# A change to a kernel

A Trainium2 kernel in raw Bass for eight cores. Each change is traced through the code before it is run; then its result is given, and at the end why.

## The inputs

From the reference program:

~~~python
kernel_name = 'mk_recurrent_d1_jaxref_2048_8c30a0'
def setup_inputs(seed: int = 0):
    np.random.seed(seed)
    _w = jnp.asarray
    def _L0_attn_setup():
        import jax, jax.numpy as jnp
        import numpy as np
        B, S, H, D = (2, 4096, 16, 128)
        HID = H * D
        C = 128
        EPS = 1e-06
        key = jax.random.key(seed)
        ks = jax.random.split(key, 9)
        sc = 0.02
        w = lambda k: jax.random.normal(k, (HID, HID), jnp.float32) * sc
        return {'x': jax.random.normal(ks[0], (B, S, HID), jnp.float32), 'Wq': w(ks[1]), 'bq': jnp.zeros((HID,), jnp.float32), 'Wk': w(ks[2]), 'bk': jnp.zeros((HID,), jnp.float32), 'Wv': w(ks[3]), 'bv': jnp.zeros((HID,), jnp.float32), 'Wo': w(ks[4]), 'bo': jnp.zeros((HID,), jnp.float32)}
    _L0_attn_in = _L0_attn_setup()
    def _L0_ffn_setup():
        import jax, jax.numpy as jnp
        import numpy as np
        EPS = 1e-05
        key = jax.random.key(seed)
        k1, k2 = jax.random.split(key)
        B, S, D_IN, D_OUT = (8, 2048, 2048, 2048)
        x = jax.random.normal(k1, (B, S, D_IN), dtype=jnp.float32)
        W = jax.random.normal(k2, (D_IN, D_OUT), dtype=jnp.float32)
        ln_w = jnp.ones((D_IN,), dtype=jnp.float32)
        ln_b = jnp.zeros((D_IN,), dtype=jnp.float32)
        return {'x': x, 'W': W, 'ln_w': ln_w, 'ln_b': ln_b}
    _L0_ffn_in = _L0_ffn_setup()
    _d = {
        "L0_attn_x": _L0_attn_in["x"],
        "L0_attn_Wq": _L0_attn_in["Wq"],
        "L0_attn_bq": _L0_attn_in["bq"],
        "L0_attn_Wk": _L0_attn_in["Wk"],
        "L0_attn_bk": _L0_attn_in["bk"],
        "L0_attn_Wv": _L0_attn_in["Wv"],
        "L0_attn_bv": _L0_attn_in["bv"],
        "L0_attn_Wo": _L0_attn_in["Wo"],
        "L0_attn_bo": _L0_attn_in["bo"],
        "L0_ffn_W": _L0_ffn_in["W"],
        "L0_ffn_ln_w": _L0_ffn_in["ln_w"],
        "L0_ffn_ln_b": _L0_ffn_in["ln_b"],
    }
    _x0 = _d["L0_attn_x"]
    _d["L0_attn_x"] = jax.random.normal(jax.random.fold_in(jax.random.key(seed), 1), (8, 4096, 2048), dtype=_x0.dtype)
    del _x0
    return _d
~~~

## The kernel

This version passes the check below. Parts that the changes do not touch are left out, as marked.

~~~python
import numpy as np
import ml_dtypes
from contextlib import ExitStack
import concourse.bass as bass
import concourse.mybir as mybir
from concourse.bass_utils import run_bass_kernel_spmd
F32 = mybir.dt.float32
BF16 = mybir.dt.bfloat16
AF = mybir.ActivationFunctionType
ALU = mybir.AluOpType
AX = mybir.AxisListType.X
S = 4096
D = 2048
H = 16
T = 1024
NP = S // T
NT = D // 128
MT = T // 128
EPS_LN = 1e-5
EPS_AT = 1e-6
N_CORES = 8
NG = 160
QK0 = 32
FO0 = 96
NCHUNK = 20
LAST_SLOT = 69
NB = 3
VP = 258
VM = H // 2 * VP
HC = 129
SCALE_SLOT = 18
def tern_slot(hb):
    return 21 + 2 * hb
TERN_AT = {tern_slot(hb): hb for hb in range(32)}
C_AT = {tern_slot(8 * n + 7) + 2: n for n in range(4)}
B_AT = {tern_slot(8 * n + 7) + 3: n for n in range(4)}
def abs_step(a):
    return 16 + 2 * a if a < 8 else QK0 + 2 * (a - 8) + 1
ABS_AT = {abs_step(a): a for a in range(16)}
def ln_step(p, m):
    if p == 0:
        return 122 + 4 * m
    return 5 + 6 * m if m < 4 else 108 + 12 * (m - 4)
LN_AT = [{ln_step(p, m): (p + 1) * MT + m for m in range(MT)} if p + 1 < NP else {}
         for p in range(NP)]
def x_step(p, m):
    return ln_step(p, m) - (5 if p == 0 or m < 4 else 6 if m == 4 else 10)
X_AT = [{x_step(p, m): (p + 1) * MT + m for m in range(MT)} if p + 1 < NP else {}
        for p in range(NP)]
def of_fo(i):
    n, m = divmod(i - FO0, 16)
    return n, m % 8, m >= 8
def turn_of_banks():
    turn = []
    for g in range(NP * NG):
        turn.append(("g", g))
        t = g - QK0
        if t == SCALE_SLOT:
            turn.append(("scale", 0))
        if t in C_AT:
            turn.append(("c", C_AT[t]))
        if t in B_AT:
            turn.append(("b", B_AT[t]))
    return turn
TURN = turn_of_banks()
PLACE = {what: k for k, what in enumerate(TURN)}
def v_ones_col(h):
    return h // 2 * VP + h % 2 * 129
def unit(p, h, s):
    return (p * H + h) * 2 + s
def slot_units(t):
    hh, r = divmod(t - 1, 4)
    def head(h, s):
        return (h, s) if 0 <= h < H else None
    if r == 0:
        return head(hh - 2, 1), head(hh - 1, 0), None
    if r == 1:
        return None, None, head(hh - 1, 0)
    if r == 2:
        return head(hh - 1, 0), head(hh - 1, 1), None
    return None, None, head(hh - 1, 1)
def build_nc():
    nc = bass.Bass("TRN2", target_bir_lowering=False, dynamic_dma_scratch_size=8192)
    x_in = nc.dram_tensor("x", [S, D], F32, kind="ExternalInput")
    y_out = nc.dram_tensor("y", [S, D], F32, kind="ExternalOutput")
    wv_in = nc.dram_tensor("w_v", [4, 128, 8192], F32, kind="ExternalInput")
    wqk_in = nc.dram_tensor("w_qk", [8, 128, 8192], F32, kind="ExternalInput")
    wo_in = nc.dram_tensor("w_o", [4, 128, 8192], F32, kind="ExternalInput")
    wf_in = nc.dram_tensor("w_f", [4, 128, 8192], F32, kind="ExternalInput")
    bq_in = nc.dram_tensor("b_q", [128, NT], F32, kind="ExternalInput")
    bk_in = nc.dram_tensor("b_k", [128, NT], F32, kind="ExternalInput")
    bv_in = nc.dram_tensor("b_v", [128, D], F32, kind="ExternalInput")
    bo_in = nc.dram_tensor("b_o", [128, D], F32, kind="ExternalInput")
    lnw_in = nc.dram_tensor("lnw", [128, NT], F32, kind="ExternalInput")
    lnb_in = nc.dram_tensor("lnb", [128, NT], F32, kind="ExternalInput")
    identb_in = nc.dram_tensor("identb", [128, 128], BF16, kind="ExternalInput")
    maskb_in = nc.dram_tensor("maskb", [128, 128], BF16, kind="ExternalInput")
    wscf = nc.dram_tensor("wscf", [4, 128, 8192], BF16, kind="Internal")
    with ExitStack() as ctx:
        e_ = ctx.enter_context
        def sb(name, shape, dt, cx=None):
            return (cx or ctx).enter_context(nc.sbuf_tensor(name, shape, dt))
# ... lines 103 to 131 left out
        with ExitStack() as cx:
# ... lines 133 to 143 left out
            with ExitStack() as cy:
                xln = [sb(f"xln{i}", [128, D], F32, cy) for i in range(2)]
                xn = [sb(f"xn{i}", [128, D], BF16, cy) for i in range(2)]
                big = [sb(f"big{i}", [128, MT * VM], BF16, cy) for i in range(2)]
                with ExitStack() as cz:
# ... lines 149 to 154 left out
        pj = [e_(nc.psum_tensor(f"pj{i}", [128, 512], F32)) for i in range(NB)]
        px = [e_(nc.psum_tensor(f"px{i}", [128, 512], F32)) for i in range(2)]
        pa = e_(nc.psum_tensor("pa", [128, 512], F32))
        po = e_(nc.psum_tensor("po", [128, 512], F32))
        pz = e_(nc.psum_tensor("pz", [128, 512], F32))
        pxt = [t.ap().bitcast(BF16) for t in px]
        ptr = pxt + [t.ap().bitcast(BF16) for t in (pa, po)]
        def sem(name):
            return e_(nc.semaphore(name))
# ... lines 164 to 166 left out
        s_x = [sem(f"x{i}") for i in range(4)]
        s_xt = [sem(f"xt{i}") for i in range(2)]
        s_xr = [sem(f"xr{i}") for i in range(4)]
        s_ys = [sem(f"ys{i}") for i in range(4)]
# ... lines 171 to 176 left out
        s_scl = sem("scl")
        s_tr = sem("tr")
        s_cmm = sem("cmm")
        s_bmm = sem("bmm")
# ... lines 181 to 187 left out
        s_wp = sem("wp")
        s_xc = sem("xc")
        s_c3 = sem("c3")
        s_cb = sem("cb")
# ... lines 192 to 207 left out
        s_bn = sem("bn")
        s_xn = sem("xn")
        s_ter = sem("ter")
        s_wsum = sem("wsum")
        s_thr = sem("thr")
        INI_ALL = 5 * 16
        def xbuf(p):
            return big[(2 * p) % 3]
        def vbuf(p):
            return big[(2 * p + 1) % 3]
        def outs(p, h, s):
            return bass.AP(vbuf(p), s * 4 * VM + h * 128,
                           [[MT * VM, 128], [VM, 4], [1, 128]])
        def kv_out(u, j):
            if j < 3:
                return px[u % 2][:, j * HC:(j + 1) * HC]
            return pz[:, u % 2 * HC:(u % 2 + 1) * HC]
        def o_out(j):
            if j < 3:
                return po[:, j * HC:(j + 1) * HC]
            return pz[:, 2 * HC:3 * HC]
        def blocks(ap):
            return ap.rearrange("p (j c) -> p j c", c=128)
        block = e_(nc.Block())
        @block.sync
        def _(sync):
            def load_first(m):
                if m >= 4:
                    sync.wait_ge(s_xn, m - 3)
                sync.dma_start(out=xfirst[m % 4][:, :],
                               in_=x_in[m * 128:(m + 1) * 128, :]
                               ).then_inc(s_x[m % 4], 16)
            def load_x(g):
                p, m = divmod(g, MT)
                if m == (0 if p == 1 else 4):
                    sync.wait_ge(s_nrm, p * 32)
                    for b in range(4):
                        sync.wait_ge(s_ot[b], 16 * 8 * p)
                sync.wait_ge(s_xn, g - 1)
                sync.dma_start(out=xln[g % 2][:, :],
                               in_=x_in[g * 128:(g + 1) * 128, :]
                               ).then_inc(s_x[g % 2], 16)
            def transpose_x(g):
                p, m = divmod(g, MT)
                if m == 0:
                    sync.wait_ge(s_mm, (p - 1) * NG)
                sync.wait_ge(s_xn, g + 1)
                sync.dma_start_transpose(
                    out=xbuf(p)[:, 0:NT * T].rearrange(
                        "p (i t) -> p i t", t=T)[:, :, m * 128:(m + 1) * 128],
                    in_=xn[g % 2][:, :]).then_inc(s_xt[g % 2], 16)
            def load_bias(p, e):
                k = p * 8 + e
                if 2 <= e < 6:
                    sync.wait_ge(s_vev, p * 32 + (e - 1) * 8)
                elif e >= 6:
                    sync.wait_ge(s_oev, p * 32 + (e - 5) * 8)
                elif p > 0:
                    sync.wait_ge(s_oev, (p - 1) * 32 + (e + 3) * 8)
                src = (bv_in, bo_in)[e // 4]
                n = e % 4
                sync.dma_start(
                    out=brow[k % 2][:, :],
                    in_=src[:, n * 512:(n + 1) * 512]
                    ).then_inc(s_br[k % 2], 16)
            def transpose_k(u, p, h, s):
                sync.wait_ge(s_kq, p * 64 + h * 4 + 2 + s + 1)
                if u >= 4:
                    sync.wait_ge(s_kv, u - 3)
                sync.dma_start_transpose(out=blocks(ktok[u % 4][:, :]),
                                         in_=kh[h % 2][:, s * 512:(s + 1) * 512]
                                         ).then_inc(s_kt[u % 4], 16)
            def transpose_out(u, p, h, s):
                sync.wait_ge(s_nrm, u + 1)
                sync.dma_start_transpose(out=outs(p, h, s), in_=otok[u % 4][:, :]
                                         ).then_inc(s_ot[u % 4], 16)
            def load_piece(k):
                n, q = divmod(k % 16, 4)
                if k < 2:
                    sync.wait_ge(s_xn, MT)
                elif k < 18:
                    sync.wait_ge(s_abs, k - 1)
                else:
                    sync.wait_ge(s_wst[k % 2], 16 * ((k - 16) // 2))
                sync.dma_start(out=stg[k % 2][:, :],
                               in_=wf_in[n, :, q * D:(q + 1) * D]
                               ).then_inc(s_stg[k % 2], 16)
            def store_piece(b):
                n, q = divmod(b, 4)
                sync.wait_ge(s_wp, 2 * b + 2)
                sync.dma_start(out=wscf[n, :, q * D:(q + 1) * D],
                               in_=wpr[b % 2][:, 0:D]
                               ).then_inc(s_wst[b % 2], 16)
            def ternary(i):
                t = i - QK0
                if i == 13:
                    sync.wait_ge(s_mm, 12)
                    load_piece(0)
                    load_piece(1)
                if i - 1 in ABS_AT:
                    load_piece(ABS_AT[i - 1] + 2)
                if t - 1 in TERN_AT and TERN_AT[t - 1] % 2 == 1:
                    store_piece(TERN_AT[t - 1] // 2)
                if t - 2 in TERN_AT and TERN_AT[t - 2] % 2 == 1:
                    b = TERN_AT[t - 2] // 2
                    if b < 14:
                        load_piece(b + 18)
            load_first(0)
            load_first(1)
            load_bias(0, 0)
            sync.wait_ge(s_w[0][1], 16)
            load_first(2)
            sync.wait_ge(s_w[0][2], 16)
            load_first(3)
            load_bias(0, 1)
            for m in range(4, MT):
                load_first(m)
            for p in range(NP):
                for i in range(NG):
                    if QK0 <= i <= QK0 + LAST_SLOT:
                        t = i - QK0
                        z = slot_units(t)[0]
                        if z:
                            transpose_out(unit(p, *z), p, *z)
                        if i < FO0 and t % 4 >= 2:
                            transpose_k(unit(p, t // 4, t % 2), p, t // 4, t % 2)
                    if p == 0:
                        ternary(i)
                    if i in (8, 16, 24, 32):
                        load_bias(p, i // 8 + 1)
                    if i in X_AT[p]:
                        load_x(X_AT[p][i])
                    if i - 2 in LN_AT[p] and p > 0:
                        transpose_x(LN_AT[p][i - 2])
                    if i < FO0:
                        continue
                    n, m, o = of_fo(i)
                    if o and m == 7:
                        if n < 2:
                            load_bias(p, 6 + n)
                        elif p + 1 < NP:
                            load_bias(p + 1, n - 2)
        @block.gpsimd
        def _(gpsimd):
            def load_chunk(c):
                p, ci = divmod(c, NCHUNK)
                sl = c % 3
                if c >= 3:
                    gpsimd.wait_ge(s_mm, 8 * (c - 2))
                if ci < 4:
                    src = wv_in[ci, :, :]
                elif ci < 12:
                    src = wqk_in[ci - 4, :, :]
                elif ci % 2 == 0:
                    n = (ci - 12) // 2
                    src = wscf[n, :, :]
                    if p == 0:
                        gpsimd.wait_ge(s_wst[0], 16 * (2 * n + 2))
                        gpsimd.wait_ge(s_wst[1], 16 * (2 * n + 2))
                else:
                    src = wo_in[(ci - 12) // 2, :, :]
                for j in range(4):
                    gpsimd.dma_start(out=ring[sl][:, j * D:(j + 1) * D],
                                     in_=src[:, j * D:(j + 1) * D]
                                     ).then_inc(s_w[sl][j], 16)
            def store_y(k):
                pn, m = divmod(k, 8)
                p, n = divmod(pn, 4)
                g = p * MT + m
                gpsimd.wait_ge(s_yd, k + 1)
                gpsimd.dma_start(
                    out=y_out[g * 128:(g + 1) * 128, n * 512:(n + 1) * 512],
                    in_=xy[k % 4][:, :]).then_inc(s_ys[k % 4], 16)
# ... lines 381 to 385 left out
            for p in range(NP):
                for i in range(NG):
                    c = p * NCHUNK + (i + 1) // 8 + 2
                    if i % 8 == 7 and c < NP * NCHUNK:
                        load_chunk(c)
                    k = p * NG + i - 1
                    if k > FO0 and (k % NG == NG - 1 or i - 1 >= FO0):
                        n, m, o = of_fo(k % NG)
                        if o:
# ... lines 395 to 399 left out
        def _(scalar):
            chain = 0
            def chained(i):
                nonlocal chain
                chain += 1
                i.then_inc(s_aseq, 1)
                scalar.wait_ge(s_aseq, chain)
            def ln_rs(g):
                i = g % 2
                p, m = divmod(g, MT)
                r2c = (p % 2) * MT + m
                scalar.wait_ge(s_bn, g + 1)
                chained(scalar.activation(lst[i][:, 0:1], mv[i][:, 1:2], AF.Ln,
                                          bias=eps_ln[:, :]))
                scalar.activation(lst[i][:, 1:2], lst[i][:, 0:1], AF.Exp, scale=-0.5
                                  ).then_inc(s_r, 1)
                chained(scalar.activation(lst[i][:, 2:3], lst[i][:, 0:1], AF.Exp,
                                          scale=-1.0))
                chained(scalar.activation(lst[i][:, 3:4], mv[i][:, 1:2], AF.Ln,
                                          bias=eps_ln[:, :], scale=lst[i][:, 2:3]))
                scalar.activation(r2[:, r2c:r2c + 1], lst[i][:, 3:4], AF.Exp,
                                  scale=-0.5).then_inc(s_r2, 1)
            def evict_qk(p, t):
                h, r = divmod(t, 4)
                j = p * 64 + t
                b = (bq, bk)[r // 2]
                scalar.wait_ge(s_mm, p * NG + QK0 + t + 1)
                bank = pj[PLACE["g", p * NG + QK0 + t] % NB]
                if j >= 2:
                    scalar.wait_ge(s_kq, j - 1)
                if p > 0 and t < 2:
                    scalar.wait_ge(s_yd, p * 32)
                scalar.activation(ee[j % 2][:, :], bank[:, :], AF.Exp,
                                  bias=b[:, h:h + 1])
                scalar.activation(er[j % 2][:, :], bank[:, :], AF.Relu,
                                  bias=b[:, h:h + 1]).then_inc(s_evq, 1)
            def state_first(u, h):
                if u % 2 == 1:
                    scalar.wait_ge(s_st, u)
                elif u >= 32:
                    scalar.wait_ge(s_st, u - 30)
                if u >= 2:
                    scalar.wait_ge(s_out, u - 1)
                scalar.copy(kvb[u % 2][:, 0:HC], state[:, h * HC:(h + 1) * HC]
                            ).then_inc(s_s0, 1)
            def state_rest(u):
                scalar.wait_ge(s_ch, u + 1)
                scalar.copy(kvb[u % 2][:, HC:4 * HC], ch[:, :]).then_inc(s_s13, 1)
            def attention(p, t):
                _, a, kv = slot_units(t)
                if a:
                    state_first(unit(p, *a), a[0])
                if kv:
                    state_rest(unit(p, *kv))
            def silu(p, n, m):
                j = (p * 4 + n) * 8 + m
                scalar.wait_ge(s_fev, j + 1)
                if j >= 8:
                    scalar.wait_ge(s_yd, j - 7)
                scalar.activation(sg[m][:, :], tf[j % 2][:, :], AF.Silu
                                  ).then_inc(s_silu, 1)
            def abs_piece(a):
                scalar.wait_ge(s_stg[a % 2], 16 * (a // 2 + 1))
                scalar.activation(stg[a % 2][:, :], stg[a % 2][:, :], AF.Abs,
                                  accum_out=wstat[:, a:a + 1]).then_inc(s_abs, 1)
            def weigh_piece(hb):
                b = hb // 2
                scalar.wait_ge(s_ter, hb + 1)
                for i in range(2):
                    c0 = (hb % 2) * 1024 + i * 512
                    k = (2 * hb + i) % 16
                    last = scalar.activation(
                        wpr[b % 2][:, c0:c0 + 512],
                        tern[b % 4][:, c0:c0 + 512], AF.Copy, scale=lnw[:, k:k + 1])
                last.then_inc(s_wp, 1)
            def ternary(i):
                t = i - QK0
                if i in ABS_AT:
                    abs_piece(ABS_AT[i])
                if t - 1 in TERN_AT:
                    weigh_piece(TERN_AT[t - 1])
                if t in C_AT:
                    n = C_AT[t]
                    scalar.wait_ge(s_cmm, n + 1)
                    if n > 0:
                        scalar.wait_ge(s_bmm, n)
                    scalar.copy(c3[0:3, :], pj[PLACE["c", n] % NB][0:3, :]
                                ).then_inc(s_c3, 1)
                if t in B_AT:
                    n = B_AT[t]
                    scalar.wait_ge(s_bmm, n + 1)
                    scalar.copy(c_b[:, n * 512:(n + 1) * 512],
                                pj[PLACE["b", n] % NB][:, :]).then_inc(s_cb, 1)
            def load_xr(p, n, m):
                k = (p * 4 + n) * 8 + m
                if k >= 4:
                    scalar.wait_ge(s_ys[k % 4], 16 * (k // 4))
                g = p * MT + m
                scalar.dma_start(out=xy[k % 4][:, :],
                               in_=x_in[g * 128:(g + 1) * 128, n * 512:(n + 1) * 512]
                               ).then_inc(s_xr[k % 4], 16)
            def copy_x(m):
                p = m // MT
                for half in range(2):
                    scalar.wait_ge(s_tr, 2 * m + half + 1)
                    last = scalar.copy(
                        xbuf(p)[:, 0:NT * T].rearrange("p (i t) -> p i t", t=T)[
                            :, half * 8:half * 8 + 8,
                            m % MT * 128:(m % MT + 1) * 128],
                        blocks(ptr[(2 * m + half) % 4][:, :]))
                last.then_inc(s_xc, 1)
            scalar.dma_start(out=identb[:, :], in_=identb_in[:, :]).then_inc(s_id, 16)
            scalar.dma_start(out=maskb[:, :], in_=maskb_in[:, :]).then_inc(s_ini, 16)
            scalar.dma_start(out=bq[:, :], in_=bq_in[:, :]).then_inc(s_ini, 16)
            scalar.dma_start(out=bk[:, :], in_=bk_in[:, :]).then_inc(s_ini, 16)
            scalar.dma_start(out=lnw[:, :], in_=lnw_in[:, :]).then_inc(s_ini, 16)
            scalar.dma_start(out=lnb[:, :], in_=lnb_in[:, :]).then_inc(s_ini, 16)
            scalar.wait_ge(s_vini, 1)
            scalar.activation(first_ln[:, :], eps_ln[:, :], AF.Ln)
            ln_rs(0)
            for m in range(MT):
                copy_x(m)
                if m <= 2:
                    ln_rs(m + 1)
                if 2 <= m < MT - 2:
                    ln_rs(m + 2)
            scalar.wait_ge(s_ini, INI_ALL)
            for p in range(NP):
                for i in range(NG):
                    t = i - QK0
                    if QK0 <= i < FO0:
                        evict_qk(p, t)
                    if 0 <= t <= LAST_SLOT:
                        attention(p, t)
                    if i >= FO0:
                        n, m, o = of_fo(i)
                        if not o:
                            silu(p, n, m)
                    if p == 0:
                        ternary(i)
                    if i in LN_AT[p]:
                        ln_rs(LN_AT[p][i])
                    if i - 3 in LN_AT[p] and p == 0:
                        copy_x(LN_AT[p][i - 3])
                    if i >= FO0:
                        if not o and m < 4:
                            load_xr(p, n, m)
                        if o and 2 <= m < 6:
                            load_xr(p, n, m + 2)
        @block.vector
        def _(vector):
            chain = 0
            def chained(i):
                nonlocal chain
                chain += 1
                i.then_inc(s_vseq, 1)
                vector.wait_ge(s_vseq, chain)
            def ln_stats(g):
                i = g % 2
                if g < MT:
                    xs = xfirst[g % 4]
                    vector.wait_ge(s_x[g % 4], 16 * (g // 4 + 1))
                else:
                    xs = xln[i]
                    vector.wait_ge(s_x[i], 16 * (2 + (g - MT) // 2 + 1))
                for j in range(4):
                    last = vector.bn_stats(bst[i][:, j * 6:(j + 1) * 6],
                                           xs[:, j * 512:(j + 1) * 512])
                chained(last)
                if g >= 2:
                    vector.wait_ge(s_r2, g - 1)
                vector.bn_aggr(mv[i][:, :], bst[i][:, :]).then_inc(s_bn, 1)
            def ln_apply(g):
                i = g % 2
                xs = xfirst[g % 4] if g < MT else xln[i]
                vector.wait_ge(s_r, g + 1)
                if g == MT:
                    vector.wait_ge(s_cb, 4)
                if 2 <= g < 2 * MT + 2:
                    vector.wait_ge(s_tr, 2 * (g - 1))
                elif g >= 2 * MT + 2:
                    vector.wait_ge(s_xt[i], 16 * ((g - 2 * MT) // 2))
                vector.tensor_scalar(xn[i][:, :], xs[:, :], mv[i][:, 0:1],
                                     lst[i][:, 1:2], ALU.subtract, ALU.mult
                                     ).then_inc(s_xn, 1)
            def evict_v(p, n, m):
                k = p * 8 + n
                vector.wait_ge(s_mm, p * NG + n * 8 + m + 1)
                if m == 0:
                    vector.wait_ge(s_br[k % 2], 16 * (k // 2 + 1))
                dst = bass.AP(vbuf(p), m * VM + n * 2 * VP,
                              [[MT * VM, 128], [VP, 2], [130, 2], [1, 128]])
                def heads(ap):
                    return ap.rearrange("p (a b c) -> p a b c", b=2, c=128)
                vector.tensor_tensor(dst, heads(pj[PLACE["g", p * NG + n * 8 + m] % NB][:, :]),
                                     heads(brow[k % 2][:, :]), ALU.add).then_inc(s_vev, 1)
            def ones_v(p):
                vector.wait_ge(s_mm, p * NG + 1)
                vector.memset(bass.AP(vbuf(p), 128,
                                      [[MT * VM, 128], [VM, MT], [VP, H // 2], [1, 2]]), 1.0)
            def finish_qk(p, t):
                h, r = divmod(t, 4)
                s = r % 2
                u = unit(p, h, s)
                j = p * 64 + t
                dst = (qh, kh)[r // 2][h % 2]
                vector.wait_ge(s_evq, j + 1)
                if u >= 4:
                    vector.wait_ge(s_out if r < 2 else s_kv, u - 3)
                vector.scalar_tensor_tensor(
                    dst[:, s * 512:(s + 1) * 512], ee[j % 2][:, :], 1.0,
                    er[j % 2][:, :], ALU.min, ALU.add).then_inc(s_kq, 1)
            def mask(u):
                vector.wait_ge(s_a, u + 1)
                if u >= 2:
                    vector.wait_ge(s_out, u - 1)
                vector.tensor_tensor(
                    blocks(am[u % 2][:, :]), blocks(pa[:, :]),
                    maskb[:, :].unsqueeze(1).broadcast_to([128, 4, 128]),
                    ALU.mult).then_inc(s_am, 1)
# ... lines 620 to 634 left out
            def normalise(u, h):
                zc, vc = (128, 0) if h % 2 == 0 else (0, 1)
                first = po[:, 0:3 * HC].rearrange("p (j c) -> p j c", c=HC)
                z, r = zi[0], zi[1]
# ... lines 639 to 645 left out
                vector.tensor_tensor(
                    blocks(otok[u % 4][:, 0:384]), first[:, :, vc:vc + 128],
                    r[:, 0:3].unsqueeze(2).broadcast_to([128, 3, 128]), ALU.mult)
                vector.tensor_scalar(otok[u % 4][:, 384:512], o_out(3)[:, vc:vc + 128],
                                     r[:, 3:4], None, ALU.mult).then_inc(s_nrm, 1)
            def attention(p, t):
                z, a, kv = slot_units(t)
                if z:
                    normalise(unit(p, *z), z[0])
                if a:
                    mask(unit(p, *a))
                if kv:
                    states(unit(p, *kv), kv[0])
            def split_lnb():
                part = lnb3[:, :].rearrange("p (i c) -> p i c", c=3)
                rest = [lnr[:, 0:NT], lnr[:, NT:2 * NT]]
                chained(vector.tensor_copy(part[:, :, 0], lnb[:, :]))
                chained(vector.tensor_tensor(rest[0], lnb[:, :], part[:, :, 0],
                                             ALU.subtract))
                chained(vector.tensor_copy(part[:, :, 1], rest[0]))
                chained(vector.tensor_tensor(rest[1], rest[0], part[:, :, 1],
                                             ALU.subtract))
                vector.tensor_copy(part[:, :, 2], rest[1]).then_inc(s_lnb, 1)
            def threshold():
                vector.wait_ge(s_abs, 16)
                vector.reduce_sum(wsum[:, :], wstat[:, :], axis=AX).then_inc(s_wsum, 1)
            def threshold_out():
                tot = pj[PLACE["scale", 0] % NB]
                vector.wait_ge(s_scl, 1)
                vector.tensor_scalar(thr[:, 0:1], tot[:, 0:1], 0.5 / (D * D), None,
                                     ALU.mult)
                vector.tensor_scalar(thr[:, 1:2], tot[:, 0:1], -0.5 / (D * D), None,
                                     ALU.mult).then_inc(s_thr, 1)
            def ternary(hb):
                b = hb // 2
                k = 16 + b
                c0 = (hb % 2) * 1024
                t = tern[b % 4][:, c0:c0 + 1024]
                w = stg[k % 2][:, c0:c0 + 1024]
                vector.wait_ge(s_stg[k % 2], 16 * (k // 2 + 1))
                vector.wait_ge(s_thr, 1)
                if b >= 4:
                    vector.wait_ge(s_cmm, b // 4)
                    vector.wait_ge(s_wp, hb - 7)
                chained(vector.tensor_scalar(t, w, thr[:, 1:2], None, ALU.is_lt))
                vector.scalar_tensor_tensor(t, w, thr[:, 0:1], t, ALU.is_gt,
                                            ALU.subtract).then_inc(s_ter, 1)
            def evict_f(p, n, m):
# ... lines 694 to 696 left out
                if j >= 2:
                    vector.wait_ge(s_silu, j - 1)
                if p == 0 and m == 0:
                    vector.wait_ge(s_cb, n + 1)
                if n == 0 and m == 0:
                    vector.wait_ge(s_r2, (p + 1) * MT)
                r2c = (p % 2) * MT + m
# ... lines 704 to 715 left out
                    vector.wait_ge(s_yd, j - 1)
                vector.tensor_tensor(to[j % 2][:, :],
                                     pj[PLACE["g", p * NG + i] % NB][:, :],
                                     brow[k % 2][:, :], ALU.add).then_inc(s_oev, 1)
                vector.wait_ge(s_oev, j + 1)
                vector.wait_ge(s_silu, j + 1)
                chained(vector.tensor_tensor(to[j % 2][:, :], to[j % 2][:, :],
                                             sg[m][:, :], ALU.mult))
                vector.wait_ge(s_xr[j % 4], 16 * (j // 4 + 1))
                vector.tensor_tensor(xy[j % 4][:, :], to[j % 2][:, :], xy[j % 4][:, :],
                                     ALU.add).then_inc(s_yd, 1)
            vector.memset(eps_ln[:, :], EPS_LN)
            vector.memset(ones_b[:, :], 1.0)
            vector.memset(ones_f[:, :], 1.0)
            vector.memset(state[:, :], 0.0).then_inc(s_vini, 1)
            ln_stats(0)
            ln_apply(0)
            ln_stats(1)
            ln_apply(1)
            ln_stats(2)
            ln_apply(2)
            ln_stats(3)
            for p in range(NP):
                for i in range(NG):
                    t = i - QK0
                    if p == 0 and i + 4 < MT:
                        ln_stats(i + 4)
                    if p == 0 and i + 3 < MT:
                        ln_apply(i + 3)
                    if p == 0 and i == QK0:
                        vector.wait_ge(s_ini, INI_ALL)
                        split_lnb()
                    if i == 0:
                        ones_v(p)
                    if i < QK0:
                        evict_v(p, i // 8, i % 8)
                    if t == 0 and 0 < p < NP - 1:
                        for b in range(2):
                            vector.wait_ge(s_xt[b], 16 * ((p - 1) * 4 + 2))
                    if 0 <= t <= LAST_SLOT:
                        attention(p, t)
                    if QK0 <= i < FO0:
                        finish_qk(p, t)
                    if i >= FO0:
                        n, m, o = of_fo(i)
                        if o:
                            evict_o(p, n, m)
                        else:
                            evict_f(p, n, m)
                    if p == 0:
                        if t == SCALE_SLOT - 1:
                            threshold()
                        if t == SCALE_SLOT:
                            threshold_out()
                        if t in TERN_AT:
                            ternary(TERN_AT[t])
                    if i in LN_AT[p]:
                        ln_stats(LN_AT[p][i])
                    if i - 1 in LN_AT[p]:
                        ln_apply(LN_AT[p][i - 1])
        @block.tensor
        def _(tensor):
            def take_bank(what):
                k = PLACE[what]
                if k >= NB:
                    kind, n = TURN[k - NB]
                    if kind == "scale":
                        tensor.wait_ge(s_thr, 1)
                    elif kind == "c":
                        tensor.wait_ge(s_c3, n + 1)
                    elif kind == "b":
                        tensor.wait_ge(s_cb, n + 1)
                    else:
                        p, i = divmod(n, NG)
                        if i < QK0:
                            tensor.wait_ge(s_vev, p * 32 + i + 1)
                        elif i < FO0:
                            tensor.wait_ge(s_evq, p * 64 + i - QK0 + 1)
                        elif (i - FO0) % 16 < 8:
                            tensor.wait_ge(
                                s_fev, p * 32 + (i - FO0) // 16 * 8 + i % 8 + 1)
                        else:
                            tensor.wait_ge(
                                s_oev, p * 32 + (i - FO0) // 16 * 8 + i % 8 + 1)
                return pj[k % NB]
            def wait_chunk(c, j):
                tensor.wait_ge(s_w[c % 3][j], 16 * (c // 3 + 1))
            def rows(p, i, c, src, m):
                bank = take_bank(("g", p * NG + i))
                for k in range(NT):
                    if p == 0 and i + 1 < MT and k == (8 if i == 0 else 4):
                        transpose_x(i + 1)
                    if i % 8 == 0 and k % 4 == 0:
                        wait_chunk(c, k // 4)
                    last = tensor.matmul(
                        bank[:, :], src(k, m), ring[c % 3][:, k * 512:(k + 1) * 512],
                        start=(k == 0), stop=(k == NT - 1))
                last.then_inc(s_mm, 1)
            def columns(p, h, r, c):
                bank = take_bank(("g", p * NG + QK0 + h * 4 + r))
                x = xbuf(p)
                base = (r // 2) * 4096 + (h % 2) * 128
                tok = (r % 2) * 512
                for k in range(NT):
                    if h % 2 == 0 and r % 2 == 0 and k % 8 == 0:
                        wait_chunk(c, r + k // 8)
                    last = tensor.matmul(
                        bank[:, :],
                        ring[c % 3][:, base + k * 256:base + k * 256 + 128],
                        x[:, k * T + tok:k * T + tok + 512],
                        start=(k == 0), stop=(k == NT - 1))
                last.then_inc(s_mm, 1)
            def scores(u, p, h, s):
                q, k = qh[h % 2], kh[h % 2]
                tensor.wait_ge(s_kq, p * 64 + h * 4 + 2 + s + 1)
                if u > 0:
                    tensor.wait_ge(s_am, u)
                for j in range(4):
                    c0 = s * 512 + j * 128
                    last = tensor.matmul(pa[:, j * 128:(j + 1) * 128],
                                         k[:, c0:c0 + 128], q[:, c0:c0 + 128],
                                         start=True, stop=True)
                last.then_inc(s_a, 1)
# ... lines 839 to 861 left out
                                  kvb[u % 2][:, j * HC:(j + 1) * HC],
                                  start=True, stop=False)
                    last = tensor.matmul(o_out(j), am[u % 2][:, j * 128:(j + 1) * 128],
                                         vbuf(p)[:, v0:v0 + HC],
                                         start=False, stop=True)
                last.then_inc(s_out, 1)
            def attention(p, t):
                z, a, kv = slot_units(t)
                if z:
                    outputs(unit(p, *z), p, *z)
                if a:
                    scores(unit(p, *a), p, *a)
                if kv:
                    outer(unit(p, *kv), p, *kv)
            def ternary(t):
                if t == SCALE_SLOT:
                    bank = take_bank(("scale", 0))
                    tensor.wait_ge(s_wsum, 1)
                    tensor.matmul(bank[:, 0:1], ones_f[:, :], wsum[:, :],
                                  start=True, stop=True).then_inc(s_scl, 1)
                if t in C_AT:
                    n = C_AT[t]
                    bank = take_bank(("c", n))
                    tensor.wait_ge(s_ter, 8 * n + 8)
                    tensor.wait_ge(s_lnb, 1)
                    for k in range(NT):
                        c0 = (k % 4) * 512
                        last = tensor.matmul(bank[0:3, :], lnb3[:, k * 3:(k + 1) * 3],
                                             tern[k // 4][:, c0:c0 + 512],
                                             start=(k == 0), stop=(k == NT - 1))
                    last.then_inc(s_cmm, 1)
                if t in B_AT:
                    n = B_AT[t]
                    bank = take_bank(("b", n))
                    tensor.wait_ge(s_c3, n + 1)
                    tensor.matmul(bank[:, :], ones_f[0:3, :], c3[0:3, :],
                                  start=True, stop=True).then_inc(s_bmm, 1)
            def transpose_x(m):
                tensor.wait_ge(s_xn, m + 1)
                if m >= 2:
                    tensor.wait_ge(s_xc, m - 1)
                for half in range(2):
                    bank = ptr[(2 * m + half) % 4]
                    for k in range(8):
                        c0 = (half * 8 + k) * 128
                        last = tensor.transpose(bank[:, k * 128:(k + 1) * 128],
                                                xn[m % 2][:, c0:c0 + 128],
                                                identb[:, :])
                    last.then_inc(s_tr, 1)
            tensor.wait_ge(s_vini, 1)
            tensor.wait_ge(s_id, 16)
            transpose_x(0)
            for p in range(NP):
                def xtile(k, m):
                    c0 = k * T + m * 128
                    return xbuf(p)[:, c0:c0 + 128]
                def otile(k, m):
                    c0 = m * VM + k * 128
                    return vbuf(p)[:, c0:c0 + 128]
                for i in range(NG):
                    t = i - QK0
                    c = p * NCHUNK + i // 8
                    if i < MT:
                        if p == 0:
                            tensor.wait_ge(s_xc, i + 1)
                        elif p == 1:
                            tensor.wait_ge(s_xc, MT + i + 1)
                        else:
                            g = (p - 2) * MT + i
                            tensor.wait_ge(s_xt[g % 2], 16 * (g // 2 + 1))
                    if i == QK0 + 4:
                        tensor.wait_ge(s_vev, (p + 1) * 32)
                    if i == FO0 + 8:
                        tensor.wait_ge(s_ot[0], 16 * 8 * (p + 1))
                        tensor.wait_ge(s_ot[2], 16 * 8 * (p + 1))
                    if i == FO0 + 12:
                        tensor.wait_ge(s_ot[1], 16 * 8 * (p + 1))
                        tensor.wait_ge(s_ot[3], 16 * 8 * (p + 1))
                    if i < QK0:
                        rows(p, i, c, xtile, i % 8)
                    elif i < FO0:
                        columns(p, t // 4, t % 4, c)
                    elif of_fo(i)[2]:
                        rows(p, i, c, otile, i % 8)
                    else:
                        rows(p, i, c, xtile, i % 8)
                    if 0 <= t <= LAST_SLOT:
                        attention(p, t)
                    if p == 0:
                        ternary(t)
                        if i - 3 in LN_AT[p]:
                            transpose_x(LN_AT[p][i - 3])
    return nc
_NC_CACHE = {}
def _get_nc():
    if "nc" not in _NC_CACHE:
        _NC_CACHE["nc"] = build_nc()
    return _NC_CACHE["nc"]
def kernel(L0_attn_x, L0_attn_Wq, L0_attn_bq, L0_attn_Wk, L0_attn_bk,
           L0_attn_Wv, L0_attn_bv, L0_attn_Wo, L0_attn_bo,
           L0_ffn_W, L0_ffn_ln_w, L0_ffn_ln_b):
    nc = _get_nc()
    x = np.ascontiguousarray(np.asarray(L0_attn_x, dtype=np.float32))
    def colmajor16(v):
        return np.ascontiguousarray(
            np.asarray(v, dtype=np.float32).reshape(NT, 128).T)
    def tiles(w, width):
        w = np.asarray(w, dtype=np.float32).reshape(NT, 128, D // width, width)
        return np.ascontiguousarray(w.transpose(2, 1, 0, 3)).reshape(
            D // width, 128, NT * width)
    def row(v):
        return np.ascontiguousarray(np.tile(
            np.asarray(v, dtype=np.float32).reshape(1, D), (128, 1)))
    common = {
        "w_v": tiles(L0_attn_Wv, 512),
        "w_qk": np.ascontiguousarray(np.concatenate(
            [tiles(L0_attn_Wq, 256), tiles(L0_attn_Wk, 256)], axis=2)),
        "w_o": tiles(L0_attn_Wo, 512),
        "w_f": tiles(L0_ffn_W, 512),
        "b_q": colmajor16(L0_attn_bq),
        "b_k": colmajor16(L0_attn_bk),
        "b_v": row(L0_attn_bv),
        "b_o": row(L0_attn_bo),
        "lnw": colmajor16(L0_ffn_ln_w),
        "lnb": colmajor16(L0_ffn_ln_b),
        "identb": np.eye(128, dtype=ml_dtypes.bfloat16),
        "maskb": np.triu(np.ones((128, 128), dtype=ml_dtypes.bfloat16)),
    }
    in_maps = []
    for b in range(N_CORES):
# ... lines 992 to 998 left out
~~~

## The check

Each version is built for the chip and then run in the instruction-level simulator with its race detector on. The run must end, and the outputs must be finite and agree with the reference within bounds. A version can fail by a data race, a semaphore race, a deadlock, NaN or inf, wrong values, a read of memory that it has not written, or a refusal by the build. The simulator fills memory that was never written with NaN and refuses most reads of bytes that still belong to an earlier tile. The race detector takes semaphore waits and drains, with what follows from them, as order. Queue order serves between TensorE's matmuls and transposes, except in the row-tile case below; on another engine it does not order a compute instruction's write after an earlier compute instruction's read, whatever the distance. It also counts as data races, when nothing orders them, two engines on one PSUM bank and 32-partition quadrant, reads included; two matmuls from different row tiles of one tiling mode into one bank and quadrant; and two Pool instructions in which different Q7 cores both read or both write the same 16 partitions, the cores being counted from each operand's start partition. A wait on an engine's compute instruction covers its earlier compute instructions. Most reads of SBUF or PSUM bytes last written under another tensor's name are refused, padding included.

## Change 1, to the kernel above

~~~diff
--- before.py
+++ after.py
@@ -43,6 +43,13 @@
     return 5 + 6 * m if m < 4 else 108 + 12 * (m - 4)
 LN_AT = [{ln_step(p, m): (p + 1) * MT + m for m in range(MT)} if p + 1 < NP else {}
          for p in range(NP)]
+def by_dma(g):
+    return g >= 2 * MT and g % MT < 4
+def nth(g):
+    if g < 2 * MT:
+        return g
+    p, m = divmod(g, MT)
+    return (p - 2) * 4 + m if m < 4 else 2 * MT + (p - 2) * 4 + m - 4
 def x_step(p, m):
     return ln_step(p, m) - (5 if p == 0 or m < 4 else 6 if m == 4 else 10)
 X_AT = [{x_step(p, m): (p + 1) * MT + m for m in range(MT)} if p + 1 < NP else {}
@@ -255,7 +262,7 @@
                 sync.dma_start_transpose(
                     out=xbuf(p)[:, 0:NT * T].rearrange(
                         "p (i t) -> p i t", t=T)[:, :, m * 128:(m + 1) * 128],
-                    in_=xn[g % 2][:, :]).then_inc(s_xt[g % 2], 16)
+                    in_=xn[g % 2][:, :]).then_inc(s_xt[nth(g) % 2], 16)
             def load_bias(p, e):
                 k = p * 8 + e
                 if 2 <= e < 6:
@@ -337,7 +344,7 @@
                         load_bias(p, i // 8 + 1)
                     if i in X_AT[p]:
                         load_x(X_AT[p][i])
-                    if i - 2 in LN_AT[p] and p > 0:
+                    if i - 2 in LN_AT[p] and by_dma(LN_AT[p][i - 2]):
                         transpose_x(LN_AT[p][i - 2])
                     if i < FO0:
                         continue
@@ -500,13 +507,14 @@
                                ).then_inc(s_xr[k % 4], 16)
             def copy_x(m):
                 p = m // MT
+                q = nth(m)
                 for half in range(2):
-                    scalar.wait_ge(s_tr, 2 * m + half + 1)
+                    scalar.wait_ge(s_tr, 2 * q + half + 1)
                     last = scalar.copy(
                         xbuf(p)[:, 0:NT * T].rearrange("p (i t) -> p i t", t=T)[
                             :, half * 8:half * 8 + 8,
                             m % MT * 128:(m % MT + 1) * 128],
-                        blocks(ptr[(2 * m + half) % 4][:, :]))
+                        blocks(ptr[(2 * q + half) % 4][:, :]))
                 last.then_inc(s_xc, 1)
             scalar.dma_start(out=identb[:, :], in_=identb_in[:, :]).then_inc(s_id, 16)
             scalar.dma_start(out=maskb[:, :], in_=maskb_in[:, :]).then_inc(s_ini, 16)
@@ -539,7 +547,7 @@
                         ternary(i)
                     if i in LN_AT[p]:
                         ln_rs(LN_AT[p][i])
-                    if i - 3 in LN_AT[p] and p == 0:
+                    if i - 3 in LN_AT[p] and not by_dma(LN_AT[p][i - 3]):
                         copy_x(LN_AT[p][i - 3])
                     if i >= FO0:
                         if not o and m < 4:
@@ -575,10 +583,12 @@
                 vector.wait_ge(s_r, g + 1)
                 if g == MT:
                     vector.wait_ge(s_cb, 4)
-                if 2 <= g < 2 * MT + 2:
-                    vector.wait_ge(s_tr, 2 * (g - 1))
-                elif g >= 2 * MT + 2:
-                    vector.wait_ge(s_xt[i], 16 * ((g - 2 * MT) // 2))
+                if g >= 2:
+                    k = nth(g - 2)
+                    if by_dma(g - 2):
+                        vector.wait_ge(s_xt[k % 2], 16 * (k // 2 + 1))
+                    else:
+                        vector.wait_ge(s_tr, 2 * (k + 1))
                 vector.tensor_scalar(xn[i][:, :], xs[:, :], mv[i][:, 0:1],
                                      lst[i][:, 1:2], ALU.subtract, ALU.mult
                                      ).then_inc(s_xn, 1)
@@ -897,11 +907,12 @@
                     tensor.matmul(bank[:, :], ones_f[0:3, :], c3[0:3, :],
                                   start=True, stop=True).then_inc(s_bmm, 1)
             def transpose_x(m):
+                q = nth(m)
                 tensor.wait_ge(s_xn, m + 1)
-                if m >= 2:
-                    tensor.wait_ge(s_xc, m - 1)
+                if q >= 2:
+                    tensor.wait_ge(s_xc, q - 1)
                 for half in range(2):
-                    bank = ptr[(2 * m + half) % 4]
+                    bank = ptr[(2 * q + half) % 4]
                     for k in range(8):
                         c0 = (half * 8 + k) * 128
                         last = tensor.transpose(bank[:, k * 128:(k + 1) * 128],
@@ -924,11 +935,12 @@
                     if i < MT:
                         if p == 0:
                             tensor.wait_ge(s_xc, i + 1)
-                        elif p == 1:
-                            tensor.wait_ge(s_xc, MT + i + 1)
                         else:
-                            g = (p - 2) * MT + i
-                            tensor.wait_ge(s_xt[g % 2], 16 * (g // 2 + 1))
+                            k = nth(p * MT + i)
+                            if by_dma(p * MT + i):
+                                tensor.wait_ge(s_xt[k % 2], 16 * (k // 2 + 1))
+                            else:
+                                tensor.wait_ge(s_xc, k + 1)
                     if i == QK0 + 4:
                         tensor.wait_ge(s_vev, (p + 1) * 32)
                     if i == FO0 + 8:
@@ -949,8 +961,8 @@
                         attention(p, t)
                     if p == 0:
                         ternary(t)
-                        if i - 3 in LN_AT[p]:
-                            transpose_x(LN_AT[p][i - 3])
+                    if i - 3 in LN_AT[p] and not by_dma(LN_AT[p][i - 3]):
+                        transpose_x(LN_AT[p][i - 3])
     return nc
 _NC_CACHE = {}
 def _get_nc():
~~~

### Trace

1. The diff in order.
   - `by_dma(g)` and `nth(g)` are new. They mark x tiles that go through the DMA transpose (g >= 16 with m < 4) and number each route.
   - Sync `transpose_x` increments `s_xt[nth(g) % 2]` instead of `s_xt[g % 2]`.
   - The sync loop issues only tiles with `by_dma`.
   - Scalar `copy_x` counts `s_tr` and picks the `ptr` bank by q = nth(m). Its loop call now runs in every pass for tiles outside `by_dma`.
   - Vector `ln_apply` waits for the consumer of tile g-2 on `s_xt` or `s_tr`.
   - Tensor `transpose_x` uses q for `s_xc` and the bank. Its i < MT waits choose `s_xt` or `s_xc`, and its loop call leaves the `p == 0` block.

2. The numbering. For g = 0..15, nth is g. For g = 16..19 it is 0..3 and for g = 24..27 it is 4..7, both on the DMA route. For g = 20..23 it is 16..19 and for g = 28..31 it is 20..23, on the TensorE route. Each route is numbered without gaps in issue order, since `LN_AT[1]` and `LN_AT[2]` run through m in order and `LN_AT[3]` is empty.

3. Pass 1, DMA tiles. `ln_step(1, m)` is 5, 11, 17, 23, so sync transposes g = 16..19 at steps 7, 13, 19, 25. k = 0 and 2 bring `s_xt[0]` to 16 and 32; k = 1 and 3 do the same for `s_xt[1]`. Could two transposes in flight share one semaphore? `ln_apply(18)` has g-2 = 16, k = 0, and waits for `s_xt[0]` at 16 before writing `xn[0]`. Sync then waits for `s_xn` at 19 before issuing g = 18. The increments are therefore separated by the full count, which is what the Trainium skill's page on DMA asks for.

4. Pass 1, TensorE tiles. g = 20..23 have `ln_step` 108, 120, 132, 144. The apply runs at 109, the transpose and copy at 111, and so on. q = 16 takes banks (32, 33) % 4 = `px0`, `px1`; q = 17 takes `pa`, `po`. Does the new PSUM write collide with VectorE reads left from attention? The last slot is t = 69, step 101, and `ln_apply(20)` follows it on VectorE. `tensor.wait_ge(s_xn, m + 1)` waits for 21, and a wait on an instruction covers VectorE's earlier reads of `px`, `pa` and `po`. For two tiles on one bank pair, q = 18 waits for `s_xc` at 17, so tile q = 16 has been copied out. These accesses are ordered.

5. The next pass's attention writes of the same banks. In pass 2, TensorE at i = 4..7 has k = 16..19 and waits for `s_xc` at 17..20. Its first attention slot comes at i = 32, after those waits. No bank is rewritten before its copy.

6. ScalarE's new SBUF write. `copy_x(20)` writes `xbuf(2)` = `big[4 % 3]` = `big[1]`, which was `vbuf(0)`. ScalarE waits for `s_tr` at 33, and that transpose follows every pass-0 matmul on TensorE; the PSUM page states that matmuls complete in program order. The pass-0 output DMAs into `vbuf(0)` were waited for by TensorE through `s_ot` in pass 0. For pass 2 the target is `big[0]` = `vbuf(1)`, and the same argument holds one pass later. The copies write token columns m = 4..7 and the DMA writes m = 0..3, which are disjoint.

7. Reuse of `xn`. `ln_apply(22)` has g-2 = 20, k = 16, and waits for `s_tr` at 34, the end of both halves. `ln_apply(20)` has k = 2 and waits for `s_xt[0]` at 32. In pass 2, `ln_apply(24)` has k = 18 and waits for `s_tr` at 38; `ln_apply(26)` has g-2 = 24, k = 4, and waits for `s_xt[0]` at 48. Each matches its producer's count.

8. Other users of `s_xt`. The VectorE loop has a wait that the diff does not touch: `if t == 0 and 0 < p < NP - 1:` followed by `vector.wait_ge(s_xt[b], 16 * ((p - 1) * 4 + 2))` for b = 0 and 1. Before the change each pass put 8 transposes on the two semaphores, four on each; hence the factor 4.
   - At p = 1, t = 0 (i = 32): the target is 16 * 2 = 32. Step 3 gives 32 on each by then, so it is met.
   - At p = 2, t = 0: the target is 16 * 6 = 96. Pass 1 now gives 32 on each, because g = 20..23 no longer increment `s_xt`.
   - Pass 2 adds g = 24..27, k = 4..7, at steps 7, 13, 19, 25: two more on each, reaching 64.

9. Can anything later lift the value to 96? The only printed `then_inc(s_xt...)` is in sync's `transpose_x`, reached only from the loop under `by_dma`. Pass 2's remaining tiles 28..31 go by TensorE, and pass 3 has no entries. The total over the kernel is 4 * 16 = 64 on each semaphore. VectorE cannot leave the wait at pass 2, i = 32.

10. What follows the stop. VectorE performs neither `attention(2, 0)` nor `finish_qk(2, 0)`, so `s_kq` stays at 128. ScalarE's `evict_qk` for j = 130 waits for `s_kq` at 129 and stops. TensorE's `scores` in pass 2 waits for `s_kq` beyond 128 and stops too. Sync waits on `s_kq` in `transpose_k`. The run cannot end.

11. Left-out lines: `columns`, `evict_f`, `evict_o`, `normalise`, `outer`, `outputs` and `states` are wholly or partly hidden. The finding does not rest on them: the waits and the only visible increments of `s_xt` are printed, and the hidden parts are not places that issue x transposes.

12. Weighing. Pass 1's new transposes, copies and counts close in steps 3 to 7, so no race precedes the stop. The stale VectorE target, 96 against a lifetime maximum of 64, is certain on every schedule. The forecast is a hang in pass 2 at slot 0.

Verdict before the run: it deadlocks (chance of passing: 2 in 100).

### Result

The version deadlocked.

~~~text
DeadlockException: Deadlock detected!
simulate(): machine quiescent with 5 timeline(s) still parked — deadlock:
  Core 0: DVE is stuck at I-7789 (EventSemaphore, just after kernel.py:604): xt0 (Sem118) is 64 and must be >= 96. Everything found on this core that adds to it has run; SP I-576 (DmaTransposeAnt, kernel.py:262) is the last in program order.
  Core 0: ACT is stuck at I-3228 (EventSemaphore, just before kernel.py:439): kq (Sem165) is 128 and must be >= 129. DVE I-7793 (TensorScalarPtr, kernel.py:619) would add 1, but comes 4 instructions after I-7789, where DVE is stuck; 127 more instructions would add to it.
  Core 0: SP is stuck at I-583 (EventSemaphore, just before kernel.py:284): kq (Sem165) is 128 and must be >= 131. DVE I-7793 (TensorScalarPtr, kernel.py:619) would add 1, but comes 4 instructions after I-7789, where DVE is stuck; 127 more instructions would add to it.
  Core 0: PL is stuck at I-1308 (EventSemaphore, just before kernel.py:377): mm (Sem142) is 357 and must be >= 360. PE I-18885 (Matmult, kernel.py:832) would add 1, but comes 16 instructions after I-18869, where PE is stuck; 282 more instructions would add to it.
  Core 0: PE is stuck at I-18869 (EventSemaphore, just before kernel.py:832): evq (Sem151) is 130 and must be >= 131. ACT I-3230 (Activation, kernel.py:441) would add 1, but comes 2 instructions after I-3228, where ACT is stuck; 125 more instructions would add to it.
~~~

## Trying a fix

Steps 8 and 9 found this fault: DVE's I-7789 is the pass 2 wait, with xt0 at its lifetime total of 64 against 96. The target must count two transposes per semaphore per pass, 16 * (2 * p), while still covering all the x transposes issued so far.

~~~diff
--- before.py
+++ after.py
@@ -762,5 +762,5 @@
                     if t == 0 and 0 < p < NP - 1:
                         for b in range(2):
-                            vector.wait_ge(s_xt[b], 16 * ((p - 1) * 4 + 2))
+                            vector.wait_ge(s_xt[b], 16 * (2 * p))
                     if 0 <= t <= LAST_SLOT:
                         attention(p, t)
~~~

The wait now asks for 32 in pass 1 and 64 in pass 2, exactly the transposes issued before slot 0, so it ends and keeps its order against DMA reads of `xn`. Later tiles are ordered through `s_tr` and `s_xc`. The remaining risk is in left-out allocations: `identb` is now read beyond pass 0, and its bytes might be shared. The printed counts otherwise close, so a pass is likely. Chance of passing: 88 in 100.

The patched version passed the check.

The run confirms that 32 and 64 suffice at slot 0 of passes 1 and 2, and the patched version passes (it was not run on a chip). The patch cures the fault: the wait stays, and no part of the change is given up. Which bytes it protects lies in left-out lines, as does the forecast's worry over `identb`. No other printed place needs mending.

## Why change 1 failed

The deciding rule comes from the code's own arithmetic: a wait above a semaphore's lifetime total never passes. Before the change, pass 1 gave each `s_xt` semaphore four transposes and the early tiles of pass 2 gave two more, just the six that the untouched wait asked for. A chip would hang as well (not run); the Trainium skill's page on debugging hangs names unsatisfiable semaphore waits as a cause.

The trace in hindsight. The forecast was right. Step 8 decided it, and step 9 closed it with the lifetime total on each semaphore.

Step 10 has one false statement: "TensorE's `scores` in pass 2 waits for `s_kq` beyond 128 and stops too". The first `scores` call of a pass comes at t = 5, after `columns`. There `take_bank` first waits for the bank's t = 2 user, `s_evq` at 2 * 64 + 3 = 131. The message shows that wait, with `evq` at 130 and `mm` at 357.

Step 8's "each pass" holds for passes 1 and 2 only: before the change, passes 0 and 3 put no transposes on `s_xt`. The targets that it computes are right.

Step 11 wrongly lists `columns` among the functions wholly or partly hidden; it is printed whole, and the forecast does not depend on that.

The result settles that `xt0` gets no hidden increment. Step 4's bank order partly rests on unprinted attention lines; the patched version passing supports it in the simulator only.

To carry over. When a change moves some increments of a semaphore to another route, recount every wait on that semaphore, including those outside the diff, in each pass against the new running total.
